# A change to a kernel

A Trainium2 kernel in raw Bass. Each change is traced through the code before it is run; then its result is given, and at the end why.

## The inputs

From the reference program:

~~~python
kernel_name = 'mk_seq_preln_d1_jaxref_r8_7d34bc'
_drawn_inputs = setup_inputs
def setup_inputs(seed: int=0):
    np.random.seed(seed)
    _w = jnp.asarray
    def _L0_attn_setup():
        import jax, jax.numpy as jnp
        import numpy as np
        key = jax.random.key(seed)
        k1, k2, k3 = jax.random.split(key, 3)
        N, S, D = (8, 256, 128)
        x = jax.random.normal(k1, (N, S, D), dtype=jnp.float32)
        std = np.sqrt(2.0 / D).astype(np.float32)
        w_lhs = jax.random.normal(k2, (1, 1, D), dtype=jnp.float32) * std
        w_rhs = jax.random.normal(k3, (1, 1, D), dtype=jnp.float32) * std
        return {'x': x, 'w_lhs': w_lhs, 'w_rhs': w_rhs}
    _L0_attn_in = _L0_attn_setup()
    def _L0_ffn_setup():
        import math
        import jax, jax.numpy as jnp
        import numpy as np
        TOP_K = 2
        _GELU_C = math.sqrt(2.0 / math.pi)
        def gelu_new(x):
            return 0.5 * x * (1.0 + jnp.tanh(_GELU_C * (x + 0.044715 * x * x * x)))
        key = jax.random.key(seed)
        ks = jax.random.split(key, 6)
        B, T, C, E, H = (2, 256, 128, 8, 512)
        s_in = 1.0 / math.sqrt(C)
        s_hid = 1.0 / math.sqrt(H)
        return {'x': jax.random.normal(ks[0], (B, T, C), dtype=jnp.float32), 'router_w': jax.random.normal(ks[1], (E, C), dtype=jnp.float32) * s_in, 'w_fc': jax.random.normal(ks[2], (E, C, H), dtype=jnp.float32) * s_in, 'b_fc': jax.random.normal(ks[3], (E, H), dtype=jnp.float32) * 0.02, 'w_proj': jax.random.normal(ks[4], (E, H, C), dtype=jnp.float32) * s_hid, 'b_proj': jax.random.normal(ks[5], (E, C), dtype=jnp.float32) * 0.02}
    _L0_ffn_in = _L0_ffn_setup()
    _d = {'L0_attn_x': _L0_attn_in['x'], 'L0_attn_w_lhs': _L0_attn_in['w_lhs'], 'L0_attn_w_rhs': _L0_attn_in['w_rhs'], 'L0_ffn_router_w': _L0_ffn_in['router_w'], 'L0_ffn_w_fc': _L0_ffn_in['w_fc'], 'L0_ffn_b_fc': _L0_ffn_in['b_fc'], 'L0_ffn_w_proj': _L0_ffn_in['w_proj'], 'L0_ffn_b_proj': _L0_ffn_in['b_proj']}
    _x0 = _d['L0_attn_x']
    _d['L0_attn_x'] = jax.random.normal(jax.random.fold_in(jax.random.key(seed), 1), (4, 1024, 128), dtype=_x0.dtype)
    del _x0
    return _d
def setup_inputs(seed=0):
    import zlib
    import numpy as np
    out = dict(_drawn_inputs(seed))
    spreads = {}
    factors = {'L0_ffn_b_fc': 6.116, 'L0_ffn_b_proj': 4.093}
    for name, (base, spread) in spreads.items():
        noise = np.random.default_rng([zlib.crc32(name.encode()), seed]).standard_normal(out[name].shape)
        drawn = base * np.exp(spread * noise) if base else spread * noise
        out[name] = jnp.asarray(drawn.astype(out[name].dtype))
    for name, factor in factors.items():
        out[name] = (out[name] * factor).astype(out[name].dtype)
    return out
~~~

## The kernel

This version passes the check below. Parts that the changes do not touch are left out, as marked.

~~~python
import math
from contextlib import ExitStack
import concourse.bass as bass
from concourse import mybir
P = 128
F32 = mybir.dt.float32
F32R = mybir.dt.float32r
F16 = mybir.dt.float16
U32 = mybir.dt.uint32
I32 = mybir.dt.int32
ALU = mybir.AluOpType
ACT = mybir.ActivationFunctionType
# ... lines 13 to 16 left out
def preln_attention_moe(nc, x, w_lhs, w_rhs, router_wT, w_fc, b_fc, w_proj, b_proj, out):
    NT = x.shape[1]
    D = x.shape[2]
    E = router_wT.shape[1]
    HID = w_fc.shape[2]
    HC = HID // P
    B = 4
    BT = NT // B
# ... lines 25 to 29 left out
    W = H * P
# ... lines 31 to 34 left out
    NH = 4
# ... lines 36 to 39 left out
    with ExitStack() as ctx:
        def sb(name, shape, dt):
            return ctx.enter_context(nc.sbuf_tensor(name, shape, dt))
        def sem(name):
            return ctx.enter_context(nc.semaphore(name))
        TU = BT // 2
        UNITS = 2 * B
        HALF = TU * P
        AUG = D + 1 + E
        RING = 12
        assert HALF == 512 and TU == 4
        res = sb("res", [P, NT, D], F32)
        h_all = sb("h_all", [P, 2 * BT * AUG], F32)
        h_aug = h_all[:, :].rearrange("p (a t c) -> p a t c", a=2, t=BT)
        hT_hi = sb("hT_hi", [P, 2, S], F32R)
        hT_lo = sb("hT_lo", [P, 2, S], F32R)
        q_hi = sb("q_hi", [P, 2, S], F32R)
# ... lines 57 to 62 stand in the diff
        neg_rows = sb("neg_rows", [P, HALF], F32R)
        ones_r = sb("ones_r", [P, P], F32R)
        inv_sum = sb("inv_sum", [P, 2, TU], F32)
        w_d = sb("w_d", [P, 3], F32)
        ident = sb("ident", [P, P], F32)
        ident16 = sb("ident16", [P, P], F16)
        stats = sb("stats", [P, 2, TU, 6], F32)
        moments = sb("moments", [P, 2, TU, 2], F32)
        var_eps = sb("var_eps", [P, 4, TU], F32)
        neg_mean = sb("neg_mean", [P, 2, TU], F32)
# ... lines 73 to 118 left out
        before = sb("before", [P, P], F16)
# ... lines 120 to 157 left out
        bank = [ctx.enter_context(nc.psum_tensor(f"bank{i}", [P, 512], F32)) for i in range(2)]
# ... lines 159 to 161 left out
        def rank_at(b):
            return bank[1][:, 0:(BT + 1) * E] if b + 1 < B else av_ps[:, 1, 256:256 + (BT + 1) * E]
# ... lines 164 to 184 left out
        qlo_made = sem("qlo_made")
        w_made = sem("w_made")
        rwhi_made = sem("rwhi_made")
        rwlo_made = sem("rwlo_made")
        hrw_made = sem("hrw_made")
        hrw_kept = sem("hrw_kept")
        xlogits_made = sem("xlogits_made")
        scored = sem("scored")
        max_made = sem("max_made")
        neg_chain = sem("neg_chain")
# ... lines 195 to 200 stand in the diff
        inv_made = sem("inv_made")
        res_made = sem("res_made")
        lgpart_made = sem("lgpart_made")
        lg_made = sem("lg_made")
        ln2_stats = sem("ln2_stats")
        ln2_moments = sem("ln2_moments")
        ln2_var = sem("ln2_var")
        ln2_mean = sem("ln2_mean")
        ln2_rstd = sem("ln2_rstd")
        ln2_shift = sem("ln2_shift")
# ... lines 211 to 219 left out
        ranks_kept = sem("ranks_kept")
# ... lines 221 to 237 left out
        gelu_done = sem("gelu_done")
        biased_made = sem("biased_made")
        gated_made = sem("gated_made")
        row_made = sem("row_made")
        returned = [sem(f"returned{a}") for a in range(NB)]
        results_in = [sem(f"results_in{b}") for b in range(B)]
        summed = sem("summed")
        added = sem("added")
        stored = sem("stored")
        block = ctx.enter_context(nc.Block())
# ... lines 248 to 255 stand in the diff
            return sc_ps[:, r % TU, :]
        def block_bank(n):
# ... lines 258 to 282 stand in the diff
            return MAXES * b + n + 1
        def exp_at(b, n):
            return EXPS * b + n + 1
        def token_tile(u, t):
            return u * TU + t
        PIECES = BT
        def piece(i):
            return raw_fc[:, i * HID:(i + 1) * HID], wfc_hi[:, i, :], wfc_lo[:, i, :]
        def over(ap, n):
            return ap.unsqueeze(1).to_broadcast([P, n, E])
        def per(ap, n):
            return ap.unsqueeze(2).to_broadcast([P, n, E])
        def make_table(eng, link, settle, group, parts=(0, 1)):
# ... lines 296 to 299 left out
            if 0 in parts:
# ... lines 301 to 303 left out
                link(eng.tensor_scalar(tiles[:, :], count[:, :], float(W - 1) if last_group else 0.0, None, ALU.add))
# ... lines 305 to 323 left out
                link(eng.tensor_scalar(last_row[:, :], count[:, :], float(-W), 0.0, ALU.add, ALU.max))
                yield
                settle()
                for i in range(3):
                    w = 1 << i
                    eng.tensor_copy(ends[i + 1][:, 0:w], ends[i][:, 0:w])
                    link(eng.tensor_tensor(ends[i + 1][:, w:E], ends[i][:, w:E], ends[i][:, 0:E - w], ALU.add))
# ... lines 331 to 335 left out
            if 1 in parts:
# ... lines 337 to 350 left out
                link(eng.tensor_reduce(e_, past[:, of, :], AX_X, ALU.add))
# ... lines 352 to 365 left out
                link(eng.tensor_reduce(row, expert_row[:, of, :], AX_X, ALU.add))
                yield
                settle()
                link(eng.tensor_reduce(last, past[:, of, :], AX_X, ALU.add))
                yield
                settle()
                link(eng.scalar_tensor_tensor(out=row, in0=k_, scalar=float(W), in1=row, op0=ALU.mult, op1=ALU.add))
# ... lines 373 to 383 left out
                link(eng.tensor_tensor(skipped[:, of], skipped[:, of], row, ALU.add))
# ... lines 385 to 393 left out
                link(eng.scalar_tensor_tensor(out=row, in0=e_, scalar=float(N), in1=last, op0=ALU.mult, op1=ALU.add))
# ... lines 395 to 401 left out
                link(eng.tensor_reduce(turn_number[:, turns], digits[:, turns, :], AX_X, ALU.add))
# ... lines 403 to 407 left out
                if not last_group:
# ... lines 409 to 416 left out
                    else:
# ... lines 418 to 420 left out
                        link(eng.tensor_tensor(used[:, :], used[:, :], taken_now[:, :], ALU.add))
# ... lines 422 to 516 left out
        def _(pool):
# ... lines 518 to 541 left out
            pool.memset(ones_r[:, :].bitcast(F32), 1.0).then_inc(consts, 1)
# ... lines 543 to 598 left out
                    pool.wait_ge(emptied, 32)
                pool.indirect_dma_start(out=slots[:, :], out_offset=bass.IndirectOffsetOnAxis(ap=slot[:, n, k:k + 1], axis=0),
                                        in_=stage[:, b % 2, t, k, :], in_offset=None).then_inc(dispatched[b % 2], 16)
            def gate_powers(b):
                pool.wait_ge(gap_made, b + 1)
                if b >= 1:
                    pool.wait_ge(slots_made, 4 * b)
                pool.tensor_tensor(gate2[:, :], euler[:, :], gap[:, :], ALU.pow).then_inc(gate_exp, 1)
            PACE_OWN = (11, 12, 13, 14, 15)
            PACE_MAX = (0, 2, 4)
# ... lines 609 to 616 stand in the diff
                for i, n in enumerate(PACE_MAX):
                    pool.wait_ge(max_made, maxed_at(b + 2, n))
                    dispatch(b, len(PACE_OWN) + i)
            def dispatch_next(b, part):
                for i, n in enumerate(PACE_NEXT):
                    if i // 4 == part:
                        pool.wait_ge(exp_made, exp_at(b + 2, n))
                        dispatch(b, len(PACE_OWN) + len(PACE_MAX) + i)
            for u in range(4):
                scale(u)
            for b in range(B):
# ... lines 628 to 633 left out
                if b >= 1:
                    scale_ln2(2 * b - 1)
                if b == 1:
                    for i in range(4, 8):
                        low_part(i)
                    clear_empty()
                    for half in range(2):
                        store_empty(half)
                if b >= 2:
                    dispatch_next(b - 2, 1)
# ... lines 644 to 650 stand in the diff
                if b == 0:
                    pool.wait_ge(peak_made, 1)
                    pool.partition_all_reduce(peaks[:, :], peak[:, :], P, RMAX).then_inc(peaks_made, 1)
                if b + 2 < B:
# ... lines 655 to 660 stand in the diff
            gate_powers(B - 1)
            LAST_SCATTERS = {3: range(0, 4), 4: range(4, 7), 5: range(7, 10), 6: range(10, 13), 7: range(13, SCATTERS)}
            def give_back(k, a):
                pool.wait_ge(row_made, k + 1)
                wait_apart(pool, gated_made, k + 1)
                for h in range(H):
                    pool.indirect_dma_start(out=results[:, :], out_offset=bass.IndirectOffsetOnAxis(ap=result_row[a][:, h:h + 1], axis=0),
                                            in_=gated[a][h], in_offset=None).then_inc(returned[a], 16)
            def step(k, a):
                for i in LAST_SCATTERS.get(k, ()) if isinstance(k, int) else ():
# ... lines 671 to 677 left out
        def _(act):
            def normalise(u, t):
                act.wait_ge(shift_made, u + 1)
                b = u // 2
                if b >= 2:
                    act.wait_ge(av_done, attended_at(EXPS * (b - 1) - 1))
                act.activation(h_aug[:, b % 2, (u % 2) * TU + t, 0:D], res[:, token_tile(u, t), :], ACT.Identity,
                               bias=shift[:, u % 2, t:t + 1], scale=rstd[:, u % 2, t:t + 1]).then_inc(h_made, 1)
            def high_parts(u):
                act.wait_ge(h_turned, u + 1)
                b = u // 2
                cols = slice((u % 2) * HALF, (u % 2 + 1) * HALF)
                src = bank[u % 2 if u < 2 else 0][:, :]
                act.activation(hT_hi[:, b % 2, cols], src, ACT.Copy).then_inc(hThi_made, 1)
                act.activation(q_hi[:, b % 2, cols], src, ACT.Copy, scale=w_d[:, 2:3]).then_inc(qhi_made, 1)
# ... lines 693 to 704 stand in the diff
                n = token_tile(u, t)
                if u >= 1:
                    act.wait_ge(h2lo_made, n - TU + 1)
                if b >= 2:
                    act.wait_ge(dispatched[b % 2], 16 * K * BT * (b // 2))
                scale = rstd2[:, b % 2, (u % 2) * TU + t:(u % 2) * TU + t + 1]
                bias = shift2[:, u % 2, t:t + 1]
                act.activation(h2[:, t, :], res[:, n, :], ACT.Identity, bias=bias, scale=scale).then_inc(h2_made, 1)
                high = stage[:, b % 2, (u % 2) * TU + t, :, :].bitcast(F16)[:, :, 0:D]
                act.activation(high, res[:, n, :].unsqueeze(1).to_broadcast([P, K, D]), ACT.Identity,
                               bias=bias, scale=scale).then_inc(h2hi_made, 1)
            def split_weights(i):
                raw, hi, lo = piece(i)
                if i == 0:
                    act.wait_ge(scales_made, 1)
                act.activation(hi, raw, ACT.Copy, scale=scale_up[:, 0:1])
                act.activation(raw, raw, ACT.Copy, scale=scale_up[:, 0:1]).then_inc(w_scaled, 1)
            act.wait_ge(rw_in, 16)
            act.activation(rw_hi[:, :], rwT[:, :], ACT.Copy).then_inc(rwhi_made, 1)
            for u in range(2):
                for t in range(TU):
                    normalise(u, t)
            act.wait_ge(w_made, 1)
# ... lines 728 to 736 stand in the diff
                keep_rows(2 * b)
                for n in range(BT):
                    exponent(b, n)
                    if n in (1, 2, 3, 4) and b + 1 < B:
                        u, t = divmod(2 * (n - 1), TU)
                        normalise(2 * b + 2 + u, t)
                        normalise(2 * b + 2 + u, t + 1)
                    if n in (2, 3, 4, 5) and b == 1:
                        split_weights(2 + n)
                    if n >= BT - 2 and b >= 1:
                        for t in (0, 1) if n == BT - 2 else (2, 3):
                            make_h2(2 * b - 1, t)
                keep_rows(2 * b + 1)
                for n in range(BT, EXPS):
# ... lines 751 to 755 left out
            for t in range(TU):
                make_h2(2 * B - 2, t)
            act.wait_ge(small_in, 32)
            expert = {}
            def copy_xT(k, a):
# ... lines 761 to 764 left out
                act.activation(xT[:, a % NH, :], bank[a % 2][:, :].bitcast(F16)[:, 0:2 * W], ACT.Copy).then_inc(xT_made, 1)
# ... lines 766 to 774 left out
            def step(k, a):
# ... lines 776 to 779 left out
                if isinstance(k, int) and k < 2:
                    for t in (0, 1) if k == 0 else (2, 3):
                        make_h2(2 * B - 1, t)
# ... lines 783 to 788 left out
        def _(pe):
            pe.wait_ge(consts, N_CONSTS)
            def turn_h(u):
                b = u // 2
                o = bank[u % 2 if u < 2 else 0]
                for t in range(TU):
                    pe.wait_ge(h_made, token_tile(u, t) + 1)
                    mm = pe.transpose(o[:, t * P:(t + 1) * P], h_aug[:, b % 2, (u % 2) * TU + t, 0:D], ident[:, :])
                mm.then_inc(h_turned, 1)
# ... lines 798 to 802 left out
            def score(b, n):
                r, c = BLOCKS[n]
                rows = slice(r * P, (r + 1) * P)
                cols = slice(c * HALF, (c + 1) * HALF)
                a = b % 2
                o = block_bank(n)
                pe.matmul(o, q_hi[:, a, rows], hT_hi[:, a, cols], start=True, stop=False, skip_group_check=True)
                pe.matmul(o, q_hi[:, a, rows], hT_lo[:, a, cols], start=False, stop=False, skip_group_check=True)
                mm = pe.matmul(o, q_lo[:, a, rows], hT_hi[:, a, cols], start=False, stop=True, skip_group_check=True)
                if n in SCORED:
                    mm.then_inc(scored, 1)
            def turn_negs(u):
                pe.wait_ge(negs_made, u + 1)
                for t in range(TU):
# ... lines 817 to 825 stand in the diff
                for t in range(TU):
                    mm = pe.matmul(att[:, t, 0:AUG], probT[:, m % RING, t * P:(t + 1) * P], h_aug[:, b % 2, exp_rows(n), :],
                                   start=(n % BT == 0 and t % 2 == 0), stop=(n % BT == BT - 1), skip_group_check=True)
                if m % GROUP == GROUP - 1:
                    mm.then_inc(av_done, 1)
            def route(b):
                pe.wait_ge(rwlo_made, 1)
                for t in range(BT):
                    rows = slice(t * P, (t + 1) * P)
                    o = bank[0][:, t * E:(t + 1) * E]
                    pe.matmul(o, hT_hi[:, b % 2, rows], rw_hi[:, :], start=True, stop=False, skip_group_check=True)
                    pe.matmul(o, hT_hi[:, b % 2, rows], rw_lo[:, :], start=False, stop=False, skip_group_check=True)
                    mm = pe.matmul(o, hT_lo[:, b % 2, rows], rw_hi[:, :], start=False, stop=True, skip_group_check=True)
                mm.then_inc(hrw_made, 1)
            def rank_batch(b):
                rank_ps = rank_at(b)
                pe.wait_ge(taken_made, b + 1)
                pe.matmul(rank_ps[:, :], before[:, :], taken[:, :, :].rearrange("p t e -> p (t e)"), start=True, stop=False,
                          skip_group_check=True)
                for t in range(BT):
                    later_tiles = rank_ps[:, (t + 1) * E:(BT + 1) * E].rearrange("p (t e) -> p t e", e=E)
                    mm = pe.matmul(later_tiles, ones16[:, :], taken[:, t:t + 1, :].to_broadcast([P, BT - t, E]), start=False,
                                   stop=(t == BT - 1), skip_group_check=True)
                mm.then_inc(ranked, 1)
            turn_h(0)
            turn_h(1)
            for b in range(B):
                if b == 0:
                    parts_made(0)
                else:
                    pe.wait_ge(exp_made, exp_at(b - 1, 8))
                score(b, 0)
# ... lines 858 to 900 stand in the diff
                pe.wait_ge(max_made, maxed_at(b, 8))
                shift_scores(1)
                score(b, 9)
                shift_scores(2)
                pe.wait_ge(exp_made, exp_at(b, 0))
                score(b, 10)
                if b >= 1:
                    pe.wait_ge(res_made, 2 * b)
                    pe.wait_ge(lgpart_made, 2 * b)
                attend(b, 0)
                pe.wait_ge(max_made, maxed_at(b, 9))
                shift_scores(3)
                attend(b, 1)
                pe.wait_ge(exp_made, exp_at(b, 1))
                score(b, 11)
                shift_scores(4)
                pe.wait_ge(exp_made, exp_at(b, 2))
                score(b, 12)
                attend(b, 2)
                pe.wait_ge(max_made, maxed_at(b, 11))
                shift_scores(5)
                attend(b, 3)
                pe.wait_ge(exp_made, exp_at(b, 3))
                score(b, 13)
                shift_scores(6)
                pe.wait_ge(exp_made, exp_at(b, 4))
                score(b, 14)
                attend(b, 4)
                pe.wait_ge(max_made, maxed_at(b, 13))
                shift_scores(7)
                pe.wait_ge(exp_made, exp_at(b, 6))
                score(b, 15)
                pe.wait_ge(exp_made, exp_at(b, 5))
                if b >= 1:
                    rank_batch(b - 1)
                attend(b, 5)
# ... lines 937 to 971 stand in the diff
                pe.wait_ge(xs_in[a], 16 * (k // NB + 1))
                if later(k, 2):
                    pe.wait_ge(xT_made, k - 1)
                o = bank[a % 2][:, :].bitcast(F16)
                for part in range(2):
                    for h in range(H):
                        x = xs[a][:, h, :].bitcast(F16)[:, part * D:(part + 1) * D]
                        mm = pe.transpose(o[:, part * W + h * P:part * W + (h + 1) * P], x, ident16[:, :])
                if isinstance(k, int) and k < 2:
                    mm.then_inc(first_turned, 1)
            def up(k, a):
# ... lines 983 to 986 left out
                for c in range(HC):
                    o = up_ps(a, c)
                    w = slice(c * P, (c + 1) * P)
                    pe.matmul(o, wfc_hi[:, e, w], xT[:, a % NH, 0:W], start=True, stop=False, skip_group_check=True)
                    pe.matmul(o, wfc_hi[:, e, w], xT[:, a % NH, W:2 * W], start=False, stop=False, skip_group_check=True)
                    mm = pe.matmul(o, wfc_lo[:, e, w], xT[:, a % NH, 0:W], start=False, stop=True, skip_group_check=True)
                mm.then_inc(stepped, 1)
            def down(k, a, of, last):
                e = of
                pe.wait_ge(gelu_done, k + 1)
                if isinstance(k, int) and k == 1:
                    pe.wait_ge(ranks_kept, B)
                if later(k, 2):
                    pe.wait_ge(biased_made, k - 1)
                for h in range(H):
                    s = slice(h * P, (h + 1) * P)
                    o = av_ps[:, a % 2, h * D:(h + 1) * D]
                    for c in range(HC):
                        mm = pe.matmul(o, hid[:, a % NH, c, s], wpr[:, e, c, :], start=(c == 0 and h == 0), stop=(c == HC - 1), skip_group_check=True)
                if last:
                    mm.then_inc(stepped, 1)
# ... lines 1008 to 1023 left out
        def _(dve):
            def take_stats(u):
                if u < 2:
                    dve.wait_ge((x0_in, x_in[0])[u], 16)
                else:
                    dve.wait_ge(x_in[u // 2], 16)
                for t in range(TU):
                    ins = dve.bn_stats(stats[:, u % 2, t, :], res[:, token_tile(u, t), :])
                ins.then_inc(stats_made, 1)
                dve.wait_ge(stats_made, u + 1)
                if u >= 2:
                    dve.wait_ge(mean_turned, u - 1)
                for t in range(TU):
                    ins = dve.bn_aggr(moments[:, u % 2, t, :], stats[:, u % 2, t, :])
                ins.then_inc(moments_made, 1)
                dve.wait_ge(moments_made, u + 1)
                if u >= 4:
                    dve.wait_ge(rstd_made, u - 3)
                dve.tensor_scalar(var_eps[:, u % 4, :], moments[:, u % 2, :, 1], EPS, None, ALU.add).then_inc(var_made, 1)
# ... lines 1043 to 1047 left out
            def low_parts(u):
# ... lines 1049 to 1051 left out
                cols = slice((u % 2) * HALF, (u % 2 + 1) * HALF)
                src = bank[u % 2 if u < 2 else 0][:, :]
# ... lines 1054 to 1056 left out
            def keep_hrw(b):
                dve.wait_ge(hrw_made, b + 1)
                o = bank[0][:, 0:BT * E].rearrange("p (t e) -> p t e", e=E)
                dve.tensor_copy(h_aug[:, b % 2, :, D + 1:AUG], o).then_inc(hrw_kept, 1)
                dve.wait_ge(hrw_kept, b + 1)
                dve.wait_ge(spread_made, 2 * b + 2)
                if b >= 2:
                    dve.wait_ge(lg_made, 2 * b - 2)
                dve.tensor_tensor(x_logits[:, b % 2, :, :], h_aug[:, b % 2, :, D + 1:AUG], bc(spread[:, b % 2, :], BT), ALU.mult).then_inc(xlogits_made, 1)
# ... lines 1066 to 1080 left out
                link(dve.tensor_scalar(peaks[:, :], peaks[:, :], 2.0 ** -90, 2.0 ** 100, ALU.max, ALU.min))
                link(dve.tensor_scalar(pow2[:, :].bitcast(U32), peaks[:, :].bitcast(U32), 0x7F800000, None, ALU.bitwise_and))
                link(dve.reciprocal(scale_up[:, :], pow2[:, :]))
                link(dve.tensor_scalar(scale_up[:, :], scale_up[:, :], TOP, None, ALU.mult))
                dve.sem_inc(scales_made, 1)
                link(dve.tensor_scalar(scale_down[:, :], pow2[:, :], 1.0 / TOP, None, ALU.mult))
            def row_max(b, n):
                r, c = BLOCKS[n]
                if n in SCORED_WITH:
                    dve.wait_ge(shifted, shifted_at(b, SCORED_WITH[n]))
# ... lines 1091 to 1096 stand in the diff
                dve.tensor_reduce(neg_max[:, half, :], neg_piece[:, half, :, :], AX_X, ALU.min).then_inc(neg_chain, 1)
                dve.wait_ge(neg_chain, 2 * u + 1)
                if u >= 1:
                    dve.wait_ge(neg_turned, u)
                dve.tensor_copy(neg_cols[:, :, 0].bitcast(F32R), neg_max[:, half, :]).then_inc(neg_chain, 1)
                dve.wait_ge(neg_chain, 2 * u + 2)
                dve.tensor_tensor(neg_cols[:, :, 1], neg_max[:, half, :], neg_cols[:, :, 0], ALU.subtract).then_inc(negs_made, 1)
            def bc(ap, n=BT):
                return ap.unsqueeze(2).to_broadcast([P, n, E])
            def add_attention(u):
                b, half = divmod(u, 2)
                dve.wait_ge(av_done, attended_at(EXPS * b + (7, 15)[half]))
                dve.reciprocal(inv_sum[:, half, :], att[:, :, D]).then_inc(inv_made, 1)
                dve.wait_ge(inv_made, u + 1)
                for t in range(TU):
                    n = token_tile(u, t)
                    ins = dve.scalar_tensor_tensor(out=res[:, n, :], in0=att[:, t, 0:D], scalar=inv_sum[:, half, t:t + 1],
                                                   in1=res[:, n, :], op0=ALU.mult, op1=ALU.add)
                ins.then_inc(res_made, 1)
                dve.tensor_tensor(lg_part[:, :, :], att[:, :, D + 1:AUG], bc(inv_sum[:, half, :], TU), ALU.mult).then_inc(lgpart_made, 1)
            def add_logits(u):
                b, half = divmod(u, 2)
                dve.wait_ge(lgpart_made, u + 1)
                dve.wait_ge(xlogits_made, b + 1)
                at = slice(half * TU, (half + 1) * TU)
                dve.tensor_tensor(lg[:, at, :], lg_part[:, :, :], x_logits[:, b % 2, at, :], ALU.add).then_inc(lg_made, 1)
            def take_stats2(u):
                dve.wait_ge(res_made, u + 1)
# ... lines 1125 to 1127 left out
            def take_moments2(u):
# ... lines 1129 to 1137 left out
                dve.tensor_scalar(var2[:, u % 2, :], moments2[:, u % 2, :, 1], EPS, None, ALU.add).then_inc(ln2_var, 1)
            def split_h2(u, t):
                n = token_tile(u, t)
                b = u // 2
                dve.wait_ge(h2_made, n + 1)
                dve.wait_ge(h2hi_made, n + 1)
                part = stage[:, b % 2, (u % 2) * TU + t, :, :].bitcast(F16)
                dve.tensor_tensor(part[:, :, D:2 * D], h2[:, t, :].unsqueeze(1).to_broadcast([P, K, D]), part[:, :, 0:D], ALU.subtract).then_inc(h2lo_made, 1)
# ... lines 1146 to 1156 left out
            def picks(b):
# ... lines 1158 to 1160 left out
                for k in range(K):
# ... lines 1162 to 1169 left out
                    route_link(dve.scalar_tensor_tensor(out=p[:, :, :], in0=p[:, :, :], scalar=-2.0 * E, in1=expert_id[:, :, :],
                                                        op0=ALU.mult, op1=ALU.add))
# ... lines 1172 to 1178 left out
                    if k == 0:
                        route_settle()
                        route_link(dve.scalar_tensor_tensor(out=lg[:, :, :], in0=p[:, :, :], scalar=-3e38, in1=lg[:, :, :],
                                                            op0=ALU.mult, op1=ALU.add))
                        yield
                route_settle()
                dve.tensor_tensor(taken[:, 0:BT, :], pick[0][:, :, :], pick[1][:, :, :], ALU.add).then_inc(taken_made, 1)
# ... lines 1186 to 1192 left out
            def keep_ranks(b):
                rank_ps = rank_at(b)
                dve.wait_ge(ranked, b + 1)
                dve.tensor_tensor(rank[:, :, :], rank_ps[:, 0:BT * E].rearrange("p (t e) -> p t e", e=E),
                                  next_slot[:, :].unsqueeze(1).to_broadcast([P, BT, E]), ALU.add).then_inc(ranks_made, 1)
                dve.wait_ge(ranks_made, b + 1)
                dve.tensor_tensor(next_slot[:, :], next_slot[:, :], rank_ps[:, BT * E:(BT + 1) * E], ALU.add).then_inc(ranks_kept, 1)
            def find_slots(b):
                at = slice(b * BT, (b + 1) * BT)
                for k in range(K):
                    route_link(dve.tensor_tensor(pick[k][:, :, :], pick[k][:, :, :], rank[:, :, :], ALU.mult))
                route_settle()
                for k in range(K):
                    ins = dve.tensor_reduce(slot_f[:, :, k], pick[k][:, :, :], AX_X, ALU.add)
                ins.then_inc(slots_made, 1)
                dve.wait_ge(slots_made, 4 * b + 1)
                dve.tensor_copy(slot[:, at, :], slot_f[:, :, :]).then_inc(slots_made, 1)
                dve.wait_ge(gate_exp, b + 1)
                route_link(dve.tensor_scalar(gate_sum[:, :], gate2[:, :], 1.0, None, ALU.add))
                route_settle()
                dve.reciprocal(gates[:, :, 0], gate_sum[:, :]).then_inc(slots_made, 1)
                dve.wait_ge(slots_made, 4 * b + 3)
                dve.tensor_tensor(gates[:, :, 1], gates[:, :, 0], gate2[:, :], ALU.mult).then_inc(slots_made, 1)
                dve.wait_ge(slots_made, 4 * b + 4)
                if b >= 2:
                    dve.wait_ge(dispatched[b % 2], 16 * K * BT * (b // 2))
                dve.tensor_copy(stage[:, b % 2, :, :, D], row_id[:, at, :])
                dve.tensor_copy(stage[:, b % 2, :, :, D + 1], gates[:, :, :]).then_inc(meta_made, 1)
            first_table = make_table(dve, note, settle, 0)
            for u in range(4):
                take_stats(u)
            dve.wait_ge(w_in, 32)
            dve.tensor_tensor(w_d[:, 2:3], w_d[:, 0:1], w_d[:, 1:2], ALU.mult).then_inc(w_made, 1)
            dve.wait_ge(rwhi_made, 1)
            dve.tensor_tensor(rw_lo[:, :], rwT[:, :], rw_hi[:, :].bitcast(F32), ALU.subtract).then_inc(rwlo_made, 1)
            dve.wait_ge(consts, N_CONSTS)
            take_spread(0)
            take_spread(1)
            low_parts(0)
            low_parts(1)
            for b in range(B):
                for n in range(8):
                    row_max(b, n)
                    if b >= 1 and n in (3, 5):
                        for t in (0, 1) if n == 3 else (2, 3):
                            split_h2(2 * b - 2, t)
                if b == 0:
                    keep_hrw(0)
                join_max(2 * b)
                row_max(b, 8)
                if b >= 1:
                    add_attention(2 * b - 1)
                row_max(b, 9)
                if b >= 1:
                    add_logits(2 * b - 1)
                    choose = picks(b - 1)
                    next(choose)
                    next(choose)
                else:
                    find_peaks(0)
                row_max(b, 10)
                if b >= 1:
# ... lines 1255 to 1281 left out
                row_max(b, 15)
                join_max(2 * b + 1)
                if b >= 1:
                    find_gap(b - 1)
                    keep_ranks(b - 1)
                if b == 0:
                    join_peaks()
                if b + 1 < B:
                    take_spread(2 * b + 2)
                    take_spread(2 * b + 3)
# ... lines 1292 to 1314 stand in the diff
                    for _ in range(14):
                        next(first_table)
                if b == B - 1:
                    for _ in first_table:
                        pass
            for t in range(TU):
                split_h2(2 * B - 2, t)
            add_attention(2 * B - 1)
            add_logits(2 * B - 1)
            take_stats2(2 * B - 1)
# ... lines 1325 to 1338 left out
            def add_bias(k, a, of):
# ... lines 1340 to 1343 left out
                dve.tensor_tensor(y, o, bpr[:, bass.ds(e, 1), :].to_broadcast([P, H, D]), ALU.add).then_inc(biased_made, 1)
# ... lines 1345 to 1351 left out
            def step(k, a):
# ... lines 1353 to 1355 left out
                if isinstance(k, int) and k == 2:
                    keep_ranks(B - 1)
                    for t in range(TU):
                        split_h2(2 * B - 1, t)
                    find_slots(B - 1)
# ... lines 1361 to 1372 left out
            for b in range(B):
# ... lines 1374 to 1377 left out
                dve.tensor_tensor(r, r, both[:, :, 0, :], ALU.add).then_inc(summed, 1)
                dve.wait_ge(summed, b + 1)
                dve.tensor_tensor(r, r, both[:, :, 1, :], ALU.add).then_inc(added, 1)
# ... lines 1381 to 1411 left out
~~~

## The check

Each version is built for the chip and then run in the instruction-level simulator with its race detector on. The run must end, and the outputs must be finite and agree with the reference within bounds. A version can fail by a data race, a semaphore race, a deadlock, NaN or inf, wrong values, a read of memory that it has not written, or a refusal by the build. The simulator fills memory that was never written with NaN and refuses most reads of bytes that still belong to an earlier tile.

## Change 1, to the kernel above

~~~diff
--- before.py
+++ after.py
@@ -57,6 +57,7 @@
         q_lo = sb("q_lo", [P, 2, S], F32R)
         prob = sb("prob", [P, RING * HALF], F32)
         probT = prob[:, :].rearrange("p (a n) -> p a n", a=RING)
+        again = sb("again", [P, TU, HALF], F32)
         neg_piece = sb("neg_piece", [P, 2, TU, 2], F32)
         neg_max = sb("neg_max", [P, 2, TU], F32)
         neg_cols = sb("neg_cols", [P, TU, P], F32)
@@ -195,6 +196,9 @@
         negs_made = sem("negs_made")
         neg_turned = sem("neg_turned")
         rows_made = sem("rows_made")
+        again_kept = sem("again_kept")
+        rows_spread = sem("rows_spread")
+        again_shifted = sem("again_shifted")
         shifted = sem("shifted")
         exp_made = sem("exp_made")
         av_done = sem("av_done")
@@ -248,8 +252,7 @@
         N_CONSTS = 22
         FIRST = [(r, c) for r in range(TU) for c in range(2)]
         SECOND = [(4, 0), (5, 0), (4, 1), (6, 0), (5, 1), (7, 0), (6, 1), (7, 1)]
-        AGAIN = [(r, 1) for r in range(TU)]
-        BLOCKS = FIRST + SECOND + AGAIN
+        BLOCKS = FIRST + SECOND
         MAXES = len(FIRST) + len(SECOND)
         EXPS = 2 * BT
         def kept(r):
@@ -258,25 +261,23 @@
             r, c = BLOCKS[n]
             if n < len(FIRST):
                 return kept(r) if c == 0 else bank[r % 2][:, :]
-            if n < MAXES:
-                return bank[(r + 1) % 2][:, :] if c == 0 else kept(r)
-            return bank[1][:, :]
-        def exp_bank(n):
-            i = (n % BT) // 2
-            if n % 2 == 0:
-                return kept(i)
-            return bank[(i + 1) % 2][:, :] if n < BT else bank[1][:, :]
+            return bank[(r + 1) % 2][:, :] if c == 0 else kept(r)
+        def exp_source(n):
+            if n < BT:
+                return bank[(n // 2 + 1) % 2][:, :] if n % 2 else kept(n // 2)
+            return kept(n - BT) if n < BT + TU else again[:, n - BT - TU, :]
         def exp_rows(n):
-            i = (n % BT) // 2
-            return (i, TU + i)[n % 2] if n < BT else (TU + i, i)[n % 2]
+            if n < BT:
+                return (n // 2, TU + n // 2)[n % 2]
+            return (n - TU, n - BT - TU)[n >= BT + TU]
         SCORED_WITH = {9: 2, 11: 4, 13: 6}
-        SCORED = [n for n in range(len(FIRST) + len(SECOND)) if n not in SCORED_WITH]
-        SHIFTED = [n for n in range(2 * BT) if n not in (8, 11, 13)]
+        SCORED = [n for n in range(MAXES) if n not in SCORED_WITH]
+        SHIFTS = BT + TU
         GROUP = 4
         def scored_at(b, n):
             return len(SCORED) * b + SCORED.index(n) + 1
         def shifted_at(b, n):
-            return len(SHIFTED) * b + sum(m < n for m in SHIFTED) + 1
+            return SHIFTS * b + n + 1
         def attended_at(m):
             return m // GROUP + 1
         def maxed_at(b, n):
@@ -609,8 +610,10 @@
             PACE_NEXT = (0, 1, 2, 3, 4, 5, 6, 7)
             SCATTERS = K * BT
             assert len(PACE_OWN) + len(PACE_MAX) + len(PACE_NEXT) == SCATTERS
-            def dispatch_own(b):
+            def dispatch_own(b, part):
                 for i, n in enumerate(PACE_OWN):
+                    if (i >= 2) != part:
+                        continue
                     pool.wait_ge(exp_made, exp_at(b + 1, n))
                     dispatch(b, i)
             def dispatch_max(b):
@@ -644,7 +647,7 @@
                 if b >= 1:
                     gate_powers(b - 1)
                 if b >= 1 and b + 1 < B:
-                    dispatch_own(b - 1)
+                    dispatch_own(b - 1, 0)
                 if b == B - 1:
                     for i in range(SCATTERS // 2):
                         dispatch(b - 1, i)
@@ -655,6 +658,8 @@
                     scale(2 * b + 4)
                     scale(2 * b + 5)
                 scale_ln2(2 * b)
+                if b >= 1 and b + 1 < B:
+                    dispatch_own(b - 1, 1)
             for i in range(SCATTERS // 2, SCATTERS):
                 dispatch(B - 2, i)
             scale_ln2(2 * B - 1)
@@ -693,12 +698,18 @@
             def keep_rows(u):
                 act.wait_ge(neg_turned, u + 1)
                 act.activation(neg_rows[:, :], bank[0][:, :], ACT.Copy).then_inc(rows_made, 1)
+            def keep_again(b, r):
+                act.wait_ge(max_made, maxed_at(b, 2 * r + 1))
+                act.activation(again[:, r, :], block_bank(2 * r + 1), ACT.Copy).then_inc(again_kept, 1)
             def exponent(b, n):
                 m = EXPS * b + n
-                act.wait_ge(shifted, shifted_at(b, n))
+                if n < SHIFTS:
+                    act.wait_ge(shifted, shifted_at(b, n))
+                else:
+                    act.wait_ge(again_shifted, TU * b + n - SHIFTS + 1)
                 if m >= RING:
                     act.wait_ge(av_done, attended_at(m - RING))
-                act.activation(probT[:, m % RING, :], exp_bank(n), ACT.Exp).then_inc(exp_made, 1)
+                act.activation(probT[:, m % RING, :], exp_source(n), ACT.Exp).then_inc(exp_made, 1)
             def make_h2(u, t):
                 act.wait_ge(ln2_shift, u + 1)
                 b = u // 2
@@ -728,9 +739,10 @@
             for u in range(2):
                 high_parts(u)
             for b in range(B):
-                if b >= 1:
-                    for t in range(TU):
-                        make_h2(2 * b - 2, t)
+                for r in range(TU):
+                    keep_again(b, r)
+                    if b >= 1:
+                        make_h2(2 * b - 2, r)
                 if b == 1:
                     for i in range(4):
                         split_weights(i)
@@ -817,9 +829,9 @@
                     mm = pe.transpose(bank[0][:, t * P:(t + 1) * P], neg_cols[:, t, :], ident[:, :])
                 mm.then_inc(neg_turned, 1)
             def shift_scores(n):
-                mm = pe.matmul(exp_bank(n), ones_r[:, :], neg_rows[:, :], start=False, stop=True, skip_group_check=True)
-                if n in SHIFTED:
-                    mm.then_inc(shifted, 1)
+                pe.matmul(exp_source(n), ones_r[:, :], neg_rows[:, :], start=False, stop=True, skip_group_check=True).then_inc(shifted, 1)
+            def spread_rows():
+                pe.matmul(bank[1][:, :], ones_r[:, :], neg_rows[:, :], start=True, stop=True, skip_group_check=True).then_inc(rows_spread, 1)
             def attend(b, n):
                 m = EXPS * b + n
                 pe.wait_ge(exp_made, m + 1)
@@ -858,43 +870,37 @@
                 if b == 0:
                     parts_made(1)
                 else:
+                    attend(b - 1, 12)
                     parts_made(2 * b + 1)
                     route(b)
-                    attend(b - 1, 10)
+                    attend(b - 1, 13)
                     pe.wait_ge(hrw_kept, b + 1)
                 score(b, 1)
                 if b >= 1:
+                    pe.wait_ge(exp_made, exp_at(b - 1, 9))
+                score(b, 2)
+                if b >= 1:
+                    pe.wait_ge(again_shifted, TU * b)
+                score(b, 3)
+                if b >= 1:
                     pe.wait_ge(exp_made, exp_at(b - 1, 10))
-                score(b, 2)
-                if b >= 1:
-                    pe.wait_ge(exp_made, exp_at(b - 1, 15))
-                score(b, 3)
-                if b >= 1:
-                    attend(b - 1, 11)
-                    pe.wait_ge(exp_made, exp_at(b - 1, 12))
                 score(b, 4)
-                pe.wait_ge(max_made, maxed_at(b, 1))
+                pe.wait_ge(again_kept, TU * b + 1)
                 score(b, 5)
                 if b >= 1:
-                    attend(b - 1, 12)
-                    pe.wait_ge(exp_made, exp_at(b - 1, 14))
+                    pe.wait_ge(exp_made, exp_at(b - 1, 11))
+                    attend(b - 1, 14)
                 score(b, 6)
-                if b >= 1:
-                    attend(b - 1, 13)
-                pe.wait_ge(max_made, maxed_at(b, 3))
+                pe.wait_ge(again_kept, TU * b + 2)
                 score(b, 7)
+                pe.wait_ge(again_kept, TU * b + 3)
                 if b == 0:
-                    pe.wait_ge(max_made, maxed_at(b, 5))
                     route(0)
-                else:
-                    attend(b - 1, 14)
-                    attend(b - 1, 15)
-                if b == 0:
                     pe.wait_ge(hrw_kept, 1)
                 else:
-                    pe.wait_ge(max_made, maxed_at(b, 5))
+                    attend(b - 1, 15)
                 turn_negs(2 * b)
-                pe.wait_ge(max_made, maxed_at(b, 7))
+                pe.wait_ge(again_kept, TU * b + 4)
                 score(b, 8)
                 pe.wait_ge(rows_made, 2 * b + 1)
                 shift_scores(0)
@@ -937,35 +943,27 @@
                 attend(b, 6)
                 pe.wait_ge(exp_made, exp_at(b, 7))
                 turn_negs(2 * b + 1)
-                if b >= 1:
-                    pe.wait_ge(ranks_kept, b)
-                score(b, 16)
                 attend(b, 7)
                 pe.wait_ge(rows_made, 2 * b + 2)
                 shift_scores(8)
-                shift_scores(9)
+                if b >= 1:
+                    pe.wait_ge(ranks_kept, b)
+                spread_rows()
                 if b + 1 < B:
                     turn_h(2 * b + 2)
+                shift_scores(9)
                 shift_scores(10)
-                pe.wait_ge(exp_made, exp_at(b, 9))
-                score(b, 17)
                 shift_scores(11)
-                shift_scores(12)
-                pe.wait_ge(exp_made, exp_at(b, 11))
-                score(b, 18)
+                pe.wait_ge(res_made, 2 * b + 1)
+                pe.wait_ge(lgpart_made, 2 * b + 1)
+                attend(b, 8)
+                attend(b, 9)
                 if b + 1 < B:
                     parts_made(2 * b + 2)
                     turn_h(2 * b + 3)
-                shift_scores(13)
-                shift_scores(14)
-                pe.wait_ge(res_made, 2 * b + 1)
-                pe.wait_ge(lgpart_made, 2 * b + 1)
-                attend(b, 8)
-                pe.wait_ge(exp_made, exp_at(b, 13))
-                score(b, 19)
-                shift_scores(15)
-                attend(b, 9)
-            for n in range(10, EXPS):
+                attend(b, 10)
+                attend(b, 11)
+            for n in range(12, EXPS):
                 attend(B - 1, n)
             expert = {}
             def turn_slots(k, a):
@@ -1091,6 +1089,10 @@
                 else:
                     dve.wait_ge(scored, scored_at(b, n))
                 dve.tensor_reduce(neg_piece[:, r // TU, r % TU, c:c + 1], block_bank(n), AX_X, ALU.max, negate=True).then_inc(max_made, 1)
+            def shift_again(b, r):
+                dve.wait_ge(rows_spread, b + 1)
+                dve.wait_ge(again_kept, TU * b + r + 1)
+                dve.tensor_tensor(again[:, r, :], again[:, r, :], bank[1][:, :], ALU.add).then_inc(again_shifted, 1)
             def join_max(u):
                 b, half = divmod(u, 2)
                 dve.wait_ge(max_made, maxed_at(b, (7, 15)[half]))
@@ -1292,23 +1294,26 @@
                 if b >= 1:
                     for t in range(TU):
                         split_h2(2 * b - 1, t)
+                add_attention(2 * b)
+                for r in (0, 1):
+                    shift_again(b, r)
                 if b + 1 < B:
                     low_parts(2 * b + 2)
-                    add_attention(2 * b)
-                    if b >= 1:
-                        find_slots(b - 1)
+                for r in (2, 3):
+                    shift_again(b, r)
+                if b + 1 < B:
                     low_parts(2 * b + 3)
-                else:
+                if b >= 1:
                     find_slots(b - 1)
-                    add_attention(2 * b)
                 if b + 2 < B:
-                    for u in (2 * b + 4, 2 * b + 5):
-                        take_stats(u)
+                    take_stats(2 * b + 4)
+                if b + 1 < B:
+                    keep_hrw(b + 1)
+                if b + 2 < B:
+                    take_stats(2 * b + 5)
                 add_logits(2 * b)
                 take_stats2(2 * b)
                 take_moments2(2 * b)
-                if b + 1 < B:
-                    keep_hrw(b + 1)
                 if b == 0:
                     find_scales()
                 if b == B - 2:
~~~

### Trace

1. Hunks, in order.
- SBUF: new `again` [128, 4, 512] fp32, 8192 bytes a partition.
- Semaphores: `again_kept`, `rows_spread`, `again_shifted`.
- `BLOCKS` loses the four AGAIN blocks.
- `exp_source` and `exp_rows` are remapped: n=8..11 read `kept(0..3)`, n=12..15 read `again`. `shifted` now counts 12 a batch.
- Pool: `dispatch_own` is split into part 0 (i=0,1) and part 1 (i=2,3,4), part 1 after `scale_ln2(2 * b)`.
- ACT: new `keep_again` copies `bank[r % 2]` to `again`; `exponent` waits on `again_shifted` for n≥12.
- ACT batch head: `keep_again(b, r)` is interleaved with `make_h2(2 * b - 2, r)`.
- PE: every `shift_scores` increments; new `spread_rows` writes `bank[1]`.
- PE first half: `max_made` waits become `again_kept` waits; attends 12..15 move.
- PE second half: scores 16..19 and shifts 12..15 go, with their `exp_made` waits at 9, 11, 13.
- DVE: new `shift_again`; the batch tail is reordered.

2. Operands and space. `keep_again` is an ACT copy from PSUM to SBUF in fp32. `shift_again` has one SBUF input and one PSUM input. The Trainium skill, page "PSUM — Partial Sum Buffer", allows a VectorE instruction one tensor input from PSUM, so it is legal. `spread_rows` writes 512 fp32 columns, one bank, with `start=True`. The SBUF total cannot be formed, since most allocations are left out.

3. Mapping. Does each exponent meet the right value rows? For n=8..11, `kept(0..3)` holds SECOND blocks (4,1), (5,1), (6,1), (7,1), and `exp_rows` gives n−4 = 4..7. For n=12..15, `again[r]` holds block 2r+1 = (r,1), and `exp_rows` gives n−12 = r. `spread_rows` forms the same `ones_r`·`neg_rows` product that the removed shifts accumulated, after `rows_made` ≥ 2b+2. Attends 8..15 stay in ascending order, so the `start` flag at n=8 and the groups of four on `av_done` hold. The arithmetic agrees.

4. Counts on `shifted`. PE issues shifts 0..11, twelve increments, equal to `SHIFTS = BT + TU` = 12. `row_max(b, 9)` waits for 12b+3, the increment of `shift_scores(2)`, issued after `score(b, 9)`. The same page states that matmuls start and complete in program order, which covers the score. `exponent(b, 12)` waits `again_shifted` ≥ 4b+1 and n=15 waits 4b+4, one per `shift_again`.

5. Banks 0 and 1, first half. `keep_again(b, r)` waits `max_made` at block 2r+1, so the DVE read of that bank is over. The next PE writers are these.
- `score(b, 5)` into bank 0 waits `again_kept` ≥ 4b+1.
- `score(b, 7)` into bank 1 waits 4b+2.
- `route(0)` and `turn_negs(2 * b)` into bank 0 wait 4b+3.
- `score(b, 8)`, block (4,0), into bank 1 waits 4b+4.
Each overwrite follows the copy out of its bank.

6. Bank 1, second half. Its last readers before `spread_rows` are `exponent(b, 5)`, covered by `pe.wait_ge(exp_made, exp_at(b, 5))`, and `keep_ranks(b - 1)`, covered by `pe.wait_ge(ranks_kept, b)`. Its next writer is `score(b + 1, 3)`, behind `pe.wait_ge(again_shifted, TU * b)`, which for next batch 1 is 4, all four shifts. After batch 3, `attend(3, 15)` waits for exponent 15, which waited for `again_shifted` ≥ 16. No overlap remains here.

7. `kept(r)` and `again` reuse. Scores 0, 2, 4, 6 of the next batch wait for exponents 8, 9, 10, 11, which are the new readers of `kept(0..3)`. `keep_again(b + 1, 0)` and `(b + 1, 1)` follow scores 1 and 3, both after `attend(b, 13)` waited for exponent 13. For r=3, score 7 follows `attend(b, 14)` and `again_kept`. For r=2 and r=3 the direct cover of exponents 14 and 15 is the `again_kept` increment of a later ACT instruction; whether the race detector takes that as completion of the earlier ACT reads the Trainium skill does not say. This stays a possible hazard, first reachable at `keep_again(1, 2)`.

8. Batch 0 tail, for cycles. `add_attention(0)` needs `av_done` ≥ 2 from `attend(0, 7)`, issued before any new PE wait. `shift_again(0, 0..1)` needs `rows_spread` ≥ 1 and `again_kept` ≥ 2, both reached. PE then gets `res_made` ≥ 1, attends 8 and 9, and calls `parts_made(2)`, fed by `low_parts(2)`. `keep_hrw(1)` needs `route(1)`, which follows `attend(0, 12)` and `parts_made(3)`; both are fed by DVE work placed earlier. The places of `high_parts` in lines 751 to 755 are left out. Batch 0 has no `make_h2` in its head, so `keep_again(0, 0..3)` wait only for `max_made` 2, 4, 6, 8, which DVE supplies as PE scores. The printed lines show no cycle.

9. Batch 1 head on ACT. The order is now `keep_again(1, 0)`, `make_h2(0, 0)`, `keep_again(1, 1)`, `make_h2(0, 1)`, and so on to `keep_again(1, 3)`, `make_h2(0, 3)`. The waits are `maxed_at(1, 2r+1)` = 16+2r+2 = 18, 20, 22, 24. Only `make_h2` increments `h2_made` in the printed code, and all its batch-loop calls need b ≥ 1, so `h2_made` is 0 on entry.

10. Batch 1 head on DVE, unchanged by the diff:
`row_max(b, n)`, then `if b >= 1 and n in (3, 5): for t in (0, 1) if n == 3 else (2, 3): split_h2(2 * b - 2, t)`, with `dve.wait_ge(h2_made, n + 1)` inside `split_h2`. Can ACT supply each `h2_made` in time?
- After `row_max(1, 3)`, `max_made` = 20. `split_h2(0, 0)` and `(0, 1)` need 1 and 2. ACT passes 18 and 20 and makes both.
- After `row_max(1, 5)`, `max_made` = 22. `split_h2(0, 2)` needs 3. ACT passes 22 and makes it.
- `split_h2(0, 3)` needs `h2_made` ≥ 4, from `make_h2(0, 3)`. That call stands behind `keep_again(1, 3)`, whose `act.wait_ge(max_made, 24)` needs `row_max(1, 6)` and `row_max(1, 7)`. Those stand behind `split_h2(0, 3)` in the DVE stream.
DVE holds at `h2_made` = 3, ACT holds at `max_made` = 22. In the earlier version all four `make_h2` calls had no `max_made` wait in front. PE stops next at `turn_negs(2)`, since `negs_made` ≥ 3 needs `join_max(2)`. The cycle does not depend on timing.

11. Pool. `(i >= 2) != part` selects i=0,1 for part 0 and i=2,3,4 for part 1, so five scatters remain and the `dispatched` totals are unchanged. These calls need b ≥ 1 and exponents 11 to 15 of batch 1, which lie beyond the cycle of step 10.

12. Weighing. The cycle between `keep_again(1, 3)` on ACT and `split_h2(0, 3)` on DVE is certain on every schedule, early in batch 1. The same-engine reuse of `again[2]` in step 7 is only possible, and it is chained through `again_kept`. A refusal for the extra 8192 bytes cannot be shown from the printed lines. The forecast is that the build succeeds, batch 0 runs, and the run hangs with `max_made` at 22 and `h2_made` at 3.

Verdict before the run: it deadlocks (chance of passing: 2 in 100).

### Result

The version deadlocked.

~~~text
DeadlockException: Deadlock detected!
simulate(): machine quiescent with 55 timeline(s) still parked — deadlock:
  core 0 I-1462: parked on SemWait { wait: SyncWait { sync_type: semaphore, id: 132, ant_name: Some("max_made"), wait_mode: sem_ge_imm, wait_value: Some(24), wait_reg: None }, receive_overhead_ns: 8 }
  core 0 I-3395: parked on SemWait { wait: SyncWait { sync_type: semaphore, id: 134, ant_name: Some("negs_made"), wait_mode: sem_ge_imm, wait_value: Some(3), wait_reg: None }, receive_overhead_ns: 29 }
[cut]
~~~

## Trying a fix

Step 10 already found this fault. The parked wait on `max_made` for 24 is `keep_again(1, 3)`, ahead of `make_h2(0, 3)`; the wait on `negs_made` for 3 is `turn_negs(2)` behind it. The rest of the message is cut. `make_h2` must precede `keep_again` in each round.

~~~diff
--- before.py
+++ after.py
@@ -741,7 +741,7 @@
             for b in range(B):
                 for r in range(TU):
-                    keep_again(b, r)
                     if b >= 1:
                         make_h2(2 * b - 2, r)
+                    keep_again(b, r)
                 if b == 1:
                     for i in range(4):
~~~

`make_h2(0, 3)` now stands only behind `keep_again(1, 2)`, whose wait for 22 is met by `row_max(1, 5)`, before `split_h2(0, 3)`. `make_h2(0, 1)` needs only 18 passed. The same holds in later batches. No count or space changes. Remaining risks are faults after batch 1's head that the hang hid. A pass is likely. Chance of passing: 85 in 100.

The patched version passed the check.

The pass confirms that the hang is gone and that no second fault lay behind it for the simulator; the patched version was not run on a chip. It is a cure and keeps every part of the change.

"`make_h2` must precede `keep_again` in each round" is too strong: only r=3 needs it, as rounds 0 to 2 could proceed. Those swaps give up copying `again[0]` ahead of `make_h2`'s waits, so `score(b, 5)` now stands behind them.

## Why change 1 failed

The rule comes from the code: a wait stops its engine's stream, so no increment may stand behind a wait for work that its consumer issues only after receiving that increment.

The passing kernel had the same DVE lines, but its four `make_h2` calls had no `max_made` wait before them in the batch head.

A chip would hang too: the Trainium skill, "Debugging Trainium Hangs", lists unsatisfiable semaphore waits as a cause of hangs.

The trace in hindsight. Step 10 decided it; the value 22 that `max_made` reaches follows from the code and is not printed in the message.

Step 8 is false in "issued before any new PE wait": `attend(0, 7)` stands behind the four new `again_kept` waits of the first half, which batch 0 meets, so the step's conclusion stands. Step 1 leaves out that attends 10 and 11 move as well, into the second half of their own batch.

Step 2 left the SBUF total open; the version built and ran, so the 8192 bytes fit. Step 8 rested on left-out lines for `high_parts`; the waits at 24 and 3 belong to batch 1. Step 7's doubt over `again[2]` and `again[3]`: the patched version adds no wait there, and the checker accepts it; that settles nothing about the chip.

To carry over. When a new waiting instruction is placed ahead of existing producers on one engine, check each producer's consumer on every other engine: compare the count the new wait needs with the count that can be reached, directly or through further engines, before that consumer blocks on the producer.
